# A change to a kernel

A Trainium2 kernel in raw Bass. Each change is traced through the code before it is run; then its result is given, and at the end why.

## The inputs

From the reference program:

~~~python
kernel_name = 'mk_lm_tower_d1_tok_ids256_r4_24edc1'
~~~

The reference program's inputs, by name, type and shape:

~~~text
x: int32 [64, 128]
fside_BS_t: float32 [64, 128]
L0_tok_weight: float32 [64, 256]
L0_attn_Wq: float32 [64, 512]
L0_attn_Wk: float32 [64, 512]
L0_attn_Wv: float32 [64, 512]
L0_attn_Wo: float32 [512, 64]
L0_ffn_router_w1: float32 [64, 32]
L0_ffn_router_b1: float32 [32]
L0_ffn_router_w2: float32 [32, 6]
L0_ffn_router_b2: float32 [6]
L0_ffn_expert_w1: float32 [6, 64, 64]
L0_ffn_expert_b1: float32 [6, 64]
L0_ffn_expert_w2: float32 [6, 64, 64]
L0_ffn_expert_b2: float32 [6, 64]
L0_ffn_expert_w3: float32 [6, 64, 64]
L0_ffn_expert_b3: float32 [6, 64]
~~~

## The kernel

This version passes the check below. Parts that the changes do not touch are left out, as marked.

~~~python
from contextlib import ExitStack
import concourse.bass as bass
from concourse import mybir
F32 = mybir.dt.float32
F32R = mybir.dt.float32r
BF16 = mybir.dt.bfloat16
I32 = mybir.dt.int32
ALU = mybir.AluOpType
ACT = mybir.ActivationFunctionType
AX = mybir.AxisListType
P = 128
D = 64
HEADS = 8
NV = 256
VK = NV // P
NB = 64
S = 128
E = 6
PAIRS = E // 2
EPS = 1e-5
SCALE = float(D) ** 0.5
CG = 8
NG = NV // CG
FB = 16
NF = D // FB
UG = 8
UNITS = NF * NG // UG
UPF = NG // UG
SP_DMAS, POOL_DMAS = 5, 3
GS_RING, G2_RING, BD_RING = 3, 3, 3
BD_DVE = 5
OB = 4
HEAD_ORDER = (0, 2, 4, 6, 1, 3, 5, 7)
T_BANKS = (2, 3, 4, 0)
TB = 8
STEPS = NB // TB
TOK = TB * S
HT = TOK // 2
RT = 18
LAG = 2
RING = 4
C_ID, C_IOTA, C_MASK, C_SEL, C_BM, C_ROW, C_END = 0, 128, 130, 138, 138 + 192, 334, 334 + 256
def build(nc, x_flat, x_t, consts, tab, wk, wqt, wvt, wo, rw1, rb1, rw2, rb2,
          w1, b1, w2, b2, w3, b3, out):
    vo_dram = nc.dram_tensor("vo_scratch", (NV, HEADS, D), F32, kind="Internal").ap()
    gate_dram = nc.dram_tensor("gate_scratch", (RING, E, TOK), F32, kind="Internal").ap()
    with ExitStack() as ctx:
        def sem(name):
            return ctx.enter_context(nc.semaphore(name))
        def sb(name, shape, dt=F32, where=ctx):
            return where.enter_context(nc.sbuf_tensor(name, shape, dt))
        PS = ctx.enter_context(nc.psum_tensor("PS", [P, 8, 512], F32))
# ... lines 53 to 65 left out
        BB = sb("BB", [D, 2, D], F32R)
# ... lines 67 to 88 left out
        AH = sb("AH", [P, NG, NV], F32R, att)
        BD = [sb(f"BD{i}", [P, 2, UG, CG, FB], F32R, att) for i in range(BD_RING)]
# ... lines 91 to 97 left out
        WVO = sb("WVO", [D, HEADS, D], F32, setup)
# ... lines 99 to 101 left out
        TS = sb("TS", [P, NG, 2, CG, HEADS], F32R, setup)
# ... lines 103 to 108 left out
        OH = [sb(f"OH{i}", [P, VK, TOK], BF16) for i in range(2)]
# ... lines 110 to 115 left out
        NN = sb("NN", [P, TB, 2, D])
# ... lines 117 to 119 left out
        RF = sb("RF", [P, TOK])
        RH = sb("RH", [P, TOK], F32R)
# ... lines 122 to 128 left out
        GT = [sb(f"GT{i}", [TB * E, P]) for i in range(2)]
        WB = [sb(f"WB{i}", [P, PAIRS, TOK]) for i in range(RING)]
        GG = [sb(f"GG{i}", [D, HT]) for i in range(RING)]
        GP = sb("GP", [D, HT], F32R)
        H1 = [sb(f"H1{q}", [P, TOK]) for q in range(PAIRS)]
        H2g = [sb(f"H2g{q}", [P, TOK]) for q in range(PAIRS)]
        OT = sb("OT", [P, HT])
        Y = [sb(f"Y{i}", [P, TB, D]) for i in range(2)]
# ... lines 137 to 152 left out
        x_ld = [sem(f"x_ld{i}") for i in range(2)]
        oh_b, r1_ok, r2_ok, h_ps, h_sb = (sem(n) for n in ("oh_b", "r1_ok", "r2_ok", "h_ps", "h_sb"))
        ln_dve, ln_act, ln_pool, nn_hi, nn_ready = (sem(n) for n in ("ln_dve", "ln_act", "ln_pool", "nn_hi", "nn_ready"))
        x_ps, x_sb, rh_ps, rf_sb, rh_hi, rh_ready = (sem(n) for n in ("x_ps", "x_sb", "rh_ps", "rf_sb", "rh_hi", "rh_ready"))
# ... lines 157 to 166 left out
        B_G, B_O, B_OT = 0, 4, 6
        B_H, B_X, B_L1, B_L2, B_Y = 0, 1, 3, 5, 7
        def x_load(eng, i):
            eng.dma_start(xb[i % 2][:], x_flat[:, i * TOK:(i + 1) * TOK].broadcast_to([P, TOK]))\
               .then_inc(x_ld[i % 2], 16)
        def send_unit(eng, n, mine, done):
            half = n // 2
            eng.wait_ge(gs_act, 2 * n + 2)
            eng.wait_ge(gs_dve, 2 * n + 2)
            if n == 0:
                eng.wait_ge(ah_dve, 4)
                eng.wait_ge(ah_pool, 4)
                eng.wait_ge(cnt_sb, 1)
                eng.wait_ge(vo_ready, 1)
            if half >= G2_RING and n % 2 == 0:
                eng.wait_ge(o_ps, 4 * ((half - G2_RING) // 2 + 1))
            for m in mine:
                row = (n % 2) * UG + m
                eng.dma_start(G2[half % G2_RING][row * CG:(row + 1) * CG, :, :],
                              Gs[n % GS_RING][:, m, :]).then_inc(done[n % GS_RING], 16)
        def unit_sent(eng, n):
            eng.wait_ge(sent_sp[n % GS_RING], 16 * SP_DMAS * (n // GS_RING + 1))
            eng.wait_ge(sent_pool[n % GS_RING], 16 * POOL_DMAS * (n // GS_RING + 1))
        def table_of(i):
            return Htab[:, :, i * TB:(i + 1) * TB, :].rearrange("p k b f -> p k (b f)")
        def upper(ap):
            return ap.bitcast(BF16).rearrange("p k (n two) -> p k n two", two=2)[:, :, :, 1]
        def two_banks(b):
            return PS[:, b:b + 2, :].rearrange("p b n -> p (b n)")
        def vo_slice(n):
            fg, r = divmod(n, UPF)
            return VOp[:, :, r * UG:(r + 1) * UG, fg * FB:(fg + 1) * FB].bitcast(F32)
        def contraction_after(n):
            fg, r = divmod(n, UPF)
            if fg == 0 or r not in (1, 2):
                return ()
            m = 4 * (fg - 1) + 2 * (r - 1)
            return m, m + 1
        def over(ap, n):
            return ap.unsqueeze(2).broadcast_to([ap.shape[0], ap.shape[1], n])
        def head_pair(ap, b):
            h = HEAD_ORDER[2 * b]
            return ap[:, :, :, h:h + 3:2].rearrange("p g c h -> p h g c")
        block = ctx.enter_context(nc.Block())
        @block.sync
        def _(sp):
            sp.dma_start(table[:], tab.rearrange("(k p) d -> p k d", p=P)).then_inc(ld_tab, 16)
            sp.dma_start(cst[:], consts).then_inc(ld_c, 16)
            sp.dma_start(wk_s[:], wk.rearrange("d (q m) -> d q m", m=P)).then_inc(ld_k, 16)
            sp.dma_start(wqt_s[:], wqt.rearrange("(q p) d -> p q d", p=P)).then_inc(ld_q, 16)
            sp.dma_start(r1_raw[:], rw1).then_inc(ld_r, 16)
            sp.dma_start(r2_raw[:], rw2).then_inc(ld_r, 16)
            sp.dma_start(rb1_s[:], rb1).then_inc(ld_r, 16)
            sp.dma_start(rb2_s[:], rb2.broadcast_to([P, E])).then_inc(ld_r, 16)
            sp.dma_start(w1_raw[:], w1).then_inc(ld_w1, 16)
            sp.wait_ge(vo_sb, VK)
            sp.dma_start(vo_dram.rearrange("(k p) h f -> p k (h f)", p=P), VOs[:]).then_inc(vo_st, 16)
            sp.wait_ge(vo_st, 16)
            for u in range(2):
                sp.dma_start(VOr[u * D:(u + 1) * D, :, :],
                             vo_dram.rearrange("(g c) h f -> (c h) g f", c=CG)).then_inc(vo_ld, 16)
            for n in range(UNITS):
                send_unit(sp, n, range(SP_DMAS), sent_sp)
            sp.wait_ge(o_ps, NF * 4)
            sp.wait_ge(h_tab, NF * 4 * VK)
            x_load(sp, 0)
            x_load(sp, 1)
            for i in range(STEPS + LAG):
                if i < STEPS:
                    if i + 2 < STEPS:
                        sp.wait_ge(oh_b, VK * (i + 1))
                        x_load(sp, i + 2)
                    sp.wait_ge(gt_sb, i + 1)
                    if i >= RING:
                        sp.wait_ge(wb_ld[i % RING], 32 * (i // RING))
                        sp.wait_ge(gg_ld[i % RING], 128 * (i // RING))
                    sp.dma_start(gate_dram[i % RING].rearrange("e (t k) -> t e k", k=S),
                                 GT[i % 2][:]).then_inc(gate_st[i % 2], 16)
                    sp.wait_ge(gate_st[i % 2], 16 * (i // 2 + 1))
                    if i >= RING:
                        sp.wait_ge(h2_sb, PAIRS * (i - RING + 1))
                        sp.wait_ge(gp_ready, i - RING + 1)
                    for e in range(2):
                        src = gate_dram[i % RING].rearrange("(q e) k -> e q k", e=2)[e:e + 1]
                        sp.dma_start(WB[i % RING][e * D:(e + 1) * D, :, :],
                                     src.broadcast_to([D, PAIRS, TOK])).then_inc(wb_ld[i % RING], 16)
                    if i == 0:
                        sp.wait_ge(gg_zero, RING)
                    for w in range(2):
                        for u in range(2):
                            for z in range(2):
                                sp.dma_start(
                                    GG[i % RING][32 * w + 12 * u + 6 * z:32 * w + 12 * u + 6 * z + 6, :],
                                    gate_dram[i % RING][:, u * HT:(u + 1) * HT],
                                ).then_inc(gg_ld[i % RING], 16)
                if i >= LAG:
                    s = i - LAG
                    sp.wait_ge(y_sb, s + 1)
                    sp.dma_start(out[s * TB:(s + 1) * TB].rearrange("t p f -> p t f"),
                                 Y[s % 2][:]).then_inc(y_st[s % 2], 16)
            for i in range(2):
                sp.wait_ge(y_st[i], 16 * (STEPS // 2))
        @block.gpsimd
        def _(pool):
            pool.memset(mhalf[:], -0.5).then_inc(const_ready, 1)
            pool.memset(ones_b[:], 1.0).then_inc(const_ready, 1)
            pool.memset(W2s[:], 0.0).then_inc(w2_zero, 1)
            pool.wait_ge(w2_zero, 1)
            for e in range(2):
                pool.dma_start(W2s[e * D:(e + 1) * D, :, e * D:(e + 1) * D],
                               w2.rearrange("(q e) h f -> e h q f", e=2)[e]).then_inc(ld_w2, 16)
            pool.wait_ge(ln0, 4)
            pool.tensor_scalar(lnt[:, 2, :], lnt[:, 1, :], 1.0 / D, EPS, ALU.mult, ALU.add).then_inc(ln0_pool, 1)
            pool.wait_ge(ln0_pool, 1)
            pool.wait_ge(const_ready, 2)
            pool.tensor_tensor(lnt[:, 3, :], lnt[:, 2, :], mhalf[:, 0:VK], ALU.pow).then_inc(ln0_pool, 1)
            for t in range(1, 8, 2):
                pool.wait_ge(ah_hi, t + 1)
                rows = slice(4 * t, 4 * t + 4)
                pool.tensor_tensor(AH[D:P, rows, :], As[t % 2][D:P], AH[D:P, rows, :].bitcast(F32),
                                   ALU.subtract).then_inc(ah_pool, 1)
            for n in range(UNITS):
                send_unit(pool, n, range(SP_DMAS, UG), sent_pool)
            pool.wait_ge(o_ps, NF * 4)
            pool.wait_ge(h_tab, NF * 4 * VK)
            for i in range(RING):
                pool.memset(GG[i][:], 0.0).then_inc(gg_zero, 1)
            pool.memset(cmp_[:], 0.0).then_inc(cmp_zero, 1)
            def cut(i):
                h = table_of(i)
                if i >= 1:
                    pool.wait_ge(nn_ready, max(i - 1, 1))
                    pool.wait_ge(h_ps, i)
                pool.tensor_tensor(r1[:], h, upper(h), ALU.subtract).then_inc(r1_ok, 1)
                pool.wait_ge(r1_ok, i + 1)
                pool.tensor_tensor(r2[i % 2][:], r1[:], upper(r1[:]), ALU.subtract).then_inc(r2_ok, 1)
            def normalise(i):
                pool.wait_ge(ln_dve, 4 * i + 3)
                pool.wait_ge(r2_ok, 1 if i == 0 else min(i + 2, STEPS))
                pool.tensor_scalar(st[:, 2, :], st[:, 1, :], 1.0 / D, EPS, ALU.mult, ALU.add).then_inc(ln_pool, 1)
                pool.wait_ge(ln_pool, 2 * i + 1)
                pool.tensor_tensor(st[:, 3, :], st[:, 2, :], mhalf[:], ALU.pow).then_inc(ln_pool, 1)
                pool.wait_ge(nn_hi, 2 * i + 2)
                pool.tensor_tensor(NN[:, :, 1, :], nrm[:], NNr[:].bitcast(F32), ALU.subtract).then_inc(nn_ready, 1)
            cut(0)
            normalise(0)
            cut(1)
            for i in range(STEPS):
                if i + 2 < STEPS:
                    cut(i + 2)
                if i + 1 < STEPS:
                    normalise(i + 1)
        @block.scalar
        def _(act):
            act.dma_start(xt_i[:], x_t).then_inc(ld_x, 16)
            act.dma_start(wvt_s[:], wvt.rearrange("(q p) d -> p q d", p=P)).then_inc(ld_v, 16)
            act.dma_start(wo_s[:], wo.rearrange("p (h o) -> p h o", o=D)).then_inc(ld_o, 16)
            act.dma_start(b1_s[:], b1).then_inc(ld_b, 16)
            act.dma_start(b2_s[:], b2).then_inc(ld_b, 16)
            act.dma_start(b3_s[:], b3).then_inc(ld_b, 16)
            act.dma_start(W3s[:], w3.rearrange("(q p) o -> p q o", p=P)).then_inc(ld_w3, 16)
            act.wait_ge(wvo_ps, 1)
            for odd in range(2):
                act.activation(WVO[:, odd::2, :], PS[0:D, 5 + 2 * odd, 0:4 * D].rearrange("p (h o) -> p h o", o=D),
                               ACT.Copy).then_inc(wvo_sb, 1)
            act.wait_ge(nT_ps, 1)
            act.activation(nT[:], PS[:, 6, 0:NV], ACT.Copy).then_inc(nT_sb, 1)
            for b in range(2):
                act.wait_ge(k_ps, b + 1)
                act.activation(kT[:, 2 * b:2 * b + 2, :].rearrange("p q c -> p (q c)"), PS[:, b, :], ACT.Copy)\
                   .then_inc(k_sb, 1)
            for k in range(VK):
                act.wait_ge(vo_ps, k + 1)
                act.activation(VOs[:, k, :], PS[:, 6 + k, :], ACT.Copy).then_inc(vo_sb, 1)
            for b in range(4):
                act.wait_ge(t_ps, b + 1)
                act.activation(head_pair(TS[:, :, 0], b),
                               PS[:, T_BANKS[b], :].rearrange("p (h g c) -> p h g c", h=2, c=CG), ACT.Copy)\
                   .then_inc(t_hi, 1)
            for t in range(8):
                act.wait_ge(lg_ps, t + 1)
                if t >= 2:
                    if t % 2 == 0:
                        act.wait_ge(ah_dve, t // 2)
                    else:
                        act.wait_ge(ah_pool, t // 2)
                b = 2 * (t % 2)
                act.activation(As[t % 2][:].rearrange("p g a -> p (g a)"),
                               PS[:, b:b + 2, :].rearrange("p b n -> p (b n)"), ACT.Sigmoid, scale=SCALE)\
                   .then_inc(as_ready, 1)
            def bd(n):
                if n == 0:
                    act.wait_ge(vo_ready, 1)
                if n >= BD_RING:
                    act.wait_ge(g_ps, 4 * (n - BD_RING + 1))
                for c in range(BD_DVE, CG):
                    ins = act.activation(BD[n % BD_RING][:, :, :, c, :], vo_slice(n), ACT.Copy,
                                         scale=cst[:, C_MASK + c:C_MASK + c + 1])
                ins.then_inc(bd_act, 1)
            def o_evac(m):
                act.wait_ge(o_ps, m + 1)
                if m >= 2:
                    act.wait_ge(ot_ps, m - 1)
                act.activation(O1[m % 2][:], PS[:, B_O + m % 2, :], ACT.Copy).then_inc(o_sb, 1)
            bd(0)
            bd(1)
            for n in range(UNITS):
                if n + 2 < UNITS:
                    bd(n + 2)
                if n >= GS_RING:
                    unit_sent(act, n - GS_RING)
                for j in (0, 2):
                    act.wait_ge(g_ps, 4 * n + j + 1)
                    act.activation(Gs[n % GS_RING][:, 2 * j:2 * j + 2, :].rearrange("p g a -> p (g a)"),
                                   PS[:, B_G + j, :], ACT.Copy).then_inc(gs_act, 1)
                for m in contraction_after(n):
                    o_evac(m)
            for m in range(4 * (NF - 1), 4 * NF):
                o_evac(m)
            def relu1(s, q):
                act.wait_ge(l1_ps, PAIRS * s + q + 1)
                if s >= 1:
                    act.wait_ge(l2_ps, PAIRS * (s - 1) + q + 1)
                act.activation(H1[q][:], two_banks(B_L1), ACT.Relu, bias=b1_s[:, q:q + 1]).then_inc(h1_sb, 1)
            def take_h(i):
                act.wait_ge(h_ps, i + 1)
                if i >= RING:
                    act.wait_ge(y_sb, i - RING + 1)
                act.activation(H2[i % RING][:].rearrange("p t f -> p (t f)"), PS[:, B_H, :], ACT.Copy)\
                   .then_inc(h_sb, 1)
            def squares(i):
                act.wait_ge(ln_dve, 4 * i + 2)
                act.activation(sq[:], xc[:], ACT.Square).then_inc(ln_act, 1)
            def rows_hi(i):
                act.wait_ge(ln_dve, 4 * i + 4)
                if i >= 1:
                    act.wait_ge(nn_ready, i)
                    act.wait_ge(x_ps, 2 * i)
                act.activation(NNr[:], nrm[:], ACT.Copy).then_inc(nn_hi, 1)
                act.wait_ge(nn_hi, 2 * i + 1)
                act.activation(NN[:, :, 0, :], NNr[:].bitcast(F32), ACT.Copy).then_inc(nn_hi, 1)
            act.wait_ge(ld_b, 48)
            act.wait_ge(ld_r, 64)
            take_h(0)
            squares(0)
            rows_hi(0)
            for i in range(STEPS + LAG):
                a, b, s, ahead = i < STEPS, i >= LAG, i - LAG, i + 1 < STEPS
                if a:
                    act.wait_ge(x_ps, 2 * i + 2)
                    if i >= RING:
                        act.wait_ge(l1_ps, PAIRS * (i - RING + 1))
                    act.activation(X2[i % RING][:], two_banks(B_X), ACT.Copy).then_inc(x_sb, 1)
                if ahead:
                    take_h(i + 1)
                if b:
                    relu1(s, 0)
                if ahead:
                    squares(i + 1)
                if a:
                    act.wait_ge(rh_ps, i + 1)
                    if i >= 1:
                        act.wait_ge(rh_ready, i)
                    act.activation(RF[:], two_banks(B_X), ACT.Relu, bias=rb1_s[:, 0:1]).then_inc(rf_sb, 1)
                    act.wait_ge(rf_sb, i + 1)
                    if i >= 1:
                        act.wait_ge(rl_ps, i)
                    act.activation(RH[:], RF[:], ACT.Copy).then_inc(rh_hi, 1)
                if b:
                    relu1(s, 1)
                if a:
                    act.wait_ge(rt_dve, RT * i + 3)
                    act.activation(ex[:], ex[:], ACT.Exp).then_inc(ex_act, 1)
                if b:
                    relu1(s, 2)
                if ahead:
                    rows_hi(i + 1)
                if a:
                    act.wait_ge(rt_dve, RT * i + 13)
                    act.activation(rt[:, 4, :], rt[:, 3, :], ACT.Exp, scale=-1.0).then_inc(ex_act, 1)
                if b:
                    act.wait_ge(l3_ps, s + 1)
                    act.activation(OT[:], PS[:, B_Y, :], ACT.Copy).then_inc(ot_sb, 1)
                if a:
                    act.wait_ge(gt_ps, i + 1)
                    if i >= 2:
                        act.wait_ge(gate_st[i % 2], 16 * (i // 2))
                    act.activation(GT[i % 2][:], PS[0:TB * E, B_L2, 0:P], ACT.Copy).then_inc(gt_sb, 1)
        @block.tensor
        def _(pe):
            pe.wait_ge(ld_v, 16)
            pe.wait_ge(ld_o, 16)
            for h in HEAD_ORDER:
                rows = slice(D * (h % 2), D * (h % 2) + D)
                ins = pe.matmul(PS[0:D, 5 + 2 * (h % 2), h // 2 * D:(h // 2 + 1) * D], wvt_s[rows, h // 2, :],
                                wo_s[rows, h, :], start=True, stop=True)
            ins.then_inc(wvo_ps, 1)
            pe.wait_ge(const_ready, 2)
            pe.wait_ge(wvo_sb, 2)
            def count(a):
                pe.wait_ge(oh_ready, a + 1)
                for b in range(OB):
                    for k in range(VK):
                        c = k * NB + a * OB + b
                        ins = pe.matmul(PS[:, 5, c:c + 1], OHt[:, a % 2, b, k * P:(k + 1) * P],
                                        ones_b[:, 0:1], start=True, stop=True)
                ins.then_inc(cnt_ps, 1)
            count(0)
            count(1)
            pe.wait_ge(ld_c, 16)
            pe.wait_ge(ln0, 6)
            for k in range(VK):
                ins = pe.transpose(PS[:, 6, k * P:(k + 1) * P], nn0[:, k].rearrange("p u d -> p (u d)"), ident)
            ins.then_inc(nT_ps, 1)
            pe.wait_ge(ld_k, 16)
            pe.wait_ge(nT_sb, 1)
            for q in range(4):
                ins = pe.matmul(PS[:, q // 2, (q % 2) * NV:(q % 2 + 1) * NV], wk_s[:, q, :], nT[0:D, :],
                                start=True, stop=True)
                if q % 2:
                    ins.then_inc(k_ps, 1)
            for k in range(VK):
                pe.matmul(PS[:, 6 + k, :], nT[0:D, k * P:(k + 1) * P],
                          WVO[:].rearrange("d h o -> d (h o)"), start=True, stop=True)\
                  .then_inc(vo_ps, 1)
            pe.wait_ge(ld_q, 16)
            pe.wait_ge(k_sb, 2)
            for x, h in enumerate(HEAD_ORDER):
                rows = slice(D * (h % 2), D * (h % 2) + D)
                ins = pe.matmul(PS[:, T_BANKS[x // 2], (x % 2) * NV:(x % 2 + 1) * NV], wqt_s[rows, h // 2, :],
                                kT[rows, h // 2, :], start=True, stop=True)
                if x % 2:
                    ins.then_inc(t_ps, 1)
                count(2 + x)
            for a in range(2 + HEADS, NB // OB):
                count(a)
            pe.wait_ge(sel_dve, 1)
            pe.wait_ge(ld_w3, 16)
            pe.wait_ge(vo_sb, 1)
            for q in range(PAIRS):
                ins = pe.matmul(PS[0:D, 6, 0:D], selb2[:, q, :], W3s[:, q, :], start=(q == 0), stop=(q == 2))
            ins.then_inc(bias_ps, 1)
            pe.wait_ge(nd_lo, 1)
# ... lines 510 to 555 left out
            def turn(m):
                pe.wait_ge(o_sb, m + 1)
                if m >= 2:
                    pe.wait_ge(h_tab, VK * (m - 1))
                for x in range(4):
                    ins = pe.transpose(PS[:, B_OT + m % 2, x * P:(x + 1) * P], O1[m % 2][:, x * P:(x + 1) * P], ident)
                ins.then_inc(ot_ps, 1)
# ... lines 563 to 571 left out
            turn(4 * NF - 1)
            def gather(i):
                pe.wait_ge(oh_b, VK * (i + 1))
                pe.wait_ge(r2_ok, i + 1)
                if i == 0:
                    pe.wait_ge(h_tab, NF * 4 * VK)
                if i >= 1:
                    pe.wait_ge(h_sb, i)
                parts = (upper(table_of(i)), upper(r1[:]), r2[i % 2][:])
                for t in range(TB):
                    for k in range(VK):
                        for x, part in enumerate(parts):
                            ins = pe.matmul(PS[:, B_H, t * D:(t + 1) * D], OH[i % 2][:, k, t * S:(t + 1) * S],
                                            part[:, k, t * D:(t + 1) * D], start=(k == 0 and x == 0),
                                            stop=(k == 1 and x == 2))
                ins.then_inc(h_ps, 1)
            def turn_rows(i):
                pe.wait_ge(nn_hi, 2 * i + 2)
                pe.wait_ge(nn_ready, i + 1)
                if i >= 1:
                    pe.wait_ge(rf_sb, i)
                for t in range(TB):
                    ins = pe.transpose(PS[:, B_X + t // 4, (t % 4) * P:(t % 4 + 1) * P],
                                       NN[:, t].rearrange("p u d -> p (u d)"), ident)
                    if t % 4 == 3:
                        ins.then_inc(x_ps, 1)
            def hidden(i):
                pe.wait_ge(x_sb, i + 1)
                if i == 0:
                    pe.wait_ge(w_lo, 4)
                for part, w in enumerate((R1hi, R1lo)):
                    for u in range(2):
                        ins = pe.matmul(PS[:, B_X + u, :], w[:], X2[i % RING][:, u * HT:(u + 1) * HT],
                                        start=(part == 0), stop=(part == 1), skip_group_check=True)
                ins.then_inc(rh_ps, 1)
            def router(i):
                pe.wait_ge(rh_ready, i + 1)
                if i > LAG:
                    pe.wait_ge(y_sb, i - LAG)
                elif i >= 1:
                    pe.wait_ge(rt_dve, RT * (i - 1) + 1)
                for t in range(TB):
                    ins = pe.matmul(PS[:, B_Y, t * E:(t + 1) * E], RH[:, t * P:(t + 1) * P], R2[:],
                                    start=True, stop=True)
                ins.then_inc(rl_ps, 1)
            def turn_gates(i):
                pe.wait_ge(gate_ready, i + 1)
                if i >= 1:
                    pe.wait_ge(gt_sb, i)
                if i >= LAG:
                    pe.wait_ge(h2_sb, PAIRS * (i - LAG + 1))
                pe.transpose(PS[0:TB * E, B_L2, 0:P], gate[:].rearrange("p t e -> p (t e)"), ident)\
                  .then_inc(gt_ps, 1)
            def layer1(s, q):
                if PAIRS * s + q >= 1:
                    pe.wait_ge(h1_sb, PAIRS * s + q)
                for part, w in enumerate((W1hi, W1lo)):
                    for u in range(2):
                        ins = pe.matmul(PS[:, B_L1 + u, :], w[:, q * P:(q + 1) * P],
                                        X2[s % RING][:, u * HT:(u + 1) * HT], start=(part == 0), stop=(part == 1),
                                        skip_group_check=True)
                ins.then_inc(l1_ps, 1)
            def layer2(s, q):
                pe.wait_ge(h1_sb, PAIRS * s + q + 1)
                if s == 0 and q == 0:
                    pe.wait_ge(ld_w2, 32)
                if q == 0:
                    pe.wait_ge(gt_sb, min(s + LAG, STEPS))
                if PAIRS * s + q >= 1:
                    pe.wait_ge(h2_sb, PAIRS * s + q)
                for u in range(2):
                    ins = pe.matmul(PS[:, B_L2 + u, :], W2s[:, q, :], H1[q][:, u * HT:(u + 1) * HT],
                                    start=True, stop=True)
                ins.then_inc(l2_ps, 1)
            def layer3(s):
                pe.wait_ge(gp_ready, s + 1)
                if s >= 1:
                    pe.wait_ge(y_sb, s)
                if s + LAG < STEPS:
                    pe.wait_ge(rt_dve, RT * (s + LAG) + 1)
                pe.matmul(PS[:, B_Y, :], BB[:].rearrange("p u o -> p (u o)"), GP[:], start=True, stop=False,
                          skip_group_check=True)
                for q in range(PAIRS):
                    pe.wait_ge(h2_sb, PAIRS * s + q + 1)
                    for u in range(2):
                        ins = pe.matmul(PS[u * D:(u + 1) * D, B_Y, :], W3s[:, q, :], H2g[q][:, u * HT:(u + 1) * HT],
                                        start=False, stop=(q == PAIRS - 1), skip_group_check=True)
                ins.then_inc(l3_ps, 1)
            def turn_out(s):
                pe.wait_ge(ot_sb, s + 1)
                for j in range(4):
                    ins = pe.transpose(PS[:, B_Y, j * P:(j + 1) * P], OT[:, j * P:(j + 1) * P], ident)
                ins.then_inc(y_ps, 1)
            gather(0)
            turn_rows(0)
            gather(1)
            for i in range(STEPS + LAG):
                a, b, s, ahead = i < STEPS, i >= LAG, i - LAG, i + 1 < STEPS
                if b:
                    layer1(s, 0)
                if a:
                    hidden(i)
                if b:
                    layer1(s, 1)
                    layer2(s, 0)
                if a:
                    router(i)
                if b:
                    layer1(s, 2)
                    layer2(s, 1)
                    layer2(s, 2)
                if i + 2 < STEPS:
                    gather(i + 2)
                if b:
                    layer3(s)
                if ahead:
                    turn_rows(i + 1)
                if a:
                    turn_gates(i)
                if b:
                    turn_out(s)
        @block.vector
        def _(dve):
            dve.wait_ge(ld_tab, 16)
            dve.tensor_reduce(lnt[:, 0, :], table[:], AX.X, ALU.add).then_inc(ln0, 1)
            dve.wait_ge(ln0, 1)
            dve.scalar_tensor_tensor(out=xc0[:], in0=lnt[:, 0, :].unsqueeze(2).broadcast_to([P, VK, D]),
                                     scalar=-1.0 / D, in1=table[:], op0=ALU.mult, op1=ALU.add).then_inc(ln0, 1)
            dve.wait_ge(ln0, 2)
            dve.tensor_tensor(sq0[:], xc0[:], xc0[:], ALU.mult).then_inc(ln0, 1)
            dve.wait_ge(ln0, 3)
            dve.tensor_reduce(lnt[:, 1, :], sq0[:], AX.X, ALU.add).then_inc(ln0, 1)
            dve.wait_ge(ld_c, 16)
            dve.wait_ge(ld_x, 16)
            dve.tensor_copy(iota_b[:], cst[:, C_ROW:C_ROW + NV]).then_inc(x_f, 1)
            dve.tensor_copy(xt_f[:], xt_i[:]).then_inc(x_f, 1)
            dve.wait_ge(x_f, 2)
            def one_hots(a):
                if a >= 2:
                    dve.wait_ge(cnt_ps, a - 1)
                for b in range(OB):
                    ins = dve.tensor_scalar(OHt[:, a % 2, b, :], iota_b[:], xt_f[:, OB * a + b:OB * a + b + 1],
                                            None, ALU.is_equal)
                ins.then_inc(oh_ready, 1)
            one_hots(0)
            one_hots(1)
            dve.wait_ge(ln0_pool, 2)
            for u in range(2):
                dve.tensor_tensor(nn0[:, :, u, :], xc0[:], lnt[:, 3, :].unsqueeze(2).broadcast_to([P, VK, D]),
                                  ALU.mult).then_inc(ln0, 1)
            dve.wait_ge(nT_sb, 1)
            dve.tensor_copy(NDhi[:], nT[:]).then_inc(nd_hi, 1)
            dve.wait_ge(nd_hi, 1)
            dve.tensor_tensor(NDlo[:], nT[:], NDhi[:].bitcast(F32), ALU.subtract).then_inc(nd_lo, 1)
            for a in range(2, NB // OB - 4):
                one_hots(a)
            dve.wait_ge(ld_b, 48)
            for q in range(PAIRS):
                ins = dve.tensor_scalar(selb2[:, q, :], cst[:, C_SEL + q * D:C_SEL + (q + 1) * D], b2_s[:, q:q + 1],
                                        None, ALU.mult)
            ins.then_inc(sel_dve, 1)
            dve.tensor_scalar(nb2_s[:], b2_s[:], -1.0, None, ALU.mult).then_inc(sel_dve, 1)
            for b in range(4):
                dve.wait_ge(t_hi, b + 1)
                v = head_pair(TS[D:P, :, 0], b)
                dve.tensor_tensor(v, PS[D:P, T_BANKS[b], :].rearrange("p (h g c) -> p h g c", h=2, c=CG),
                                  v.bitcast(F32), ALU.subtract).then_inc(t_lo, 1)
                one_hots(NB // OB - 4 + b)
            dve.wait_ge(t_lo, 4)
            for x in range(2):
                g = slice(x * NG // 2, (x + 1) * NG // 2)
                dve.tensor_copy(TS[:, g, 1], TS[:, g, 0].bitcast(F32)).then_inc(t_dup, 1)
            dve.wait_ge(cnt_ps, NB // OB)
            dve.tensor_copy(cnt[:].rearrange("p k b -> p (k b)"), PS[:, 5, 0:VK * NB]).then_inc(cnt_sb, 1)
            for t in range(8):
# ... lines 747 to 759 left out
            def bd(n):
                if n == 0:
                    dve.wait_ge(vo_ready, 1)
                if n >= BD_RING:
                    dve.wait_ge(g_ps, 4 * (n - BD_RING + 1))
                for c in range(BD_DVE):
                    ins = dve.tensor_scalar(BD[n % BD_RING][:, :, :, c, :], vo_slice(n),
                                            cst[:, C_MASK + c:C_MASK + c + 1], None, ALU.mult)
                ins.then_inc(bd_dve, 1)
# ... lines 769 to 826 left out
            for m in range(4 * (NF - 1) - 1, 4 * NF):
                table_rows(m)
            def one_hot_ids(i):
                dve.wait_ge(x_ld[i % 2], 16 * (i // 2 + 1))
                if i >= 2:
                    dve.wait_ge(h_ps, i - 1)
                for k in range(VK):
                    dve.tensor_scalar(OH[i % 2][:, k, :], xb[i % 2][:], cst[:, C_IOTA + k:C_IOTA + k + 1], None,
                                      ALU.is_equal).then_inc(oh_b, 1)
            def centre(i):
                dve.wait_ge(h_sb, i + 1)
                dve.tensor_reduce(st[:, 0, :], H2[i % RING][:], AX.X, ALU.add).then_inc(ln_dve, 1)
                dve.wait_ge(ln_dve, 4 * i + 1)
                dve.scalar_tensor_tensor(out=xc[:], in0=over(st[:, 0, :], D), scalar=-1.0 / D,
                                         in1=H2[i % RING][:], op0=ALU.mult, op1=ALU.add).then_inc(ln_dve, 1)
            def variance(i):
                dve.wait_ge(ln_act, i + 1)
                dve.tensor_reduce(st[:, 1, :], sq[:], AX.X, ALU.add).then_inc(ln_dve, 1)
            def normalise(i):
                dve.wait_ge(ln_pool, 2 * i + 2)
                if i >= 1:
                    dve.wait_ge(nn_ready, i)
                dve.tensor_tensor(nrm[:], xc[:], over(st[:, 3, :], D), ALU.mult).then_inc(ln_dve, 1)
            def gate2(s, q):
                dve.wait_ge(l2_ps, PAIRS * s + q + 1)
                if q == 0:
                    dve.wait_ge(wb_ld[s % RING], 32 * (s // RING + 1))
                if s >= 1 and q == 0:
                    dve.wait_ge(l3_ps, s)
                dve.scalar_tensor_tensor(out=H2g[q][:], in0=two_banks(B_L2), scalar=nb2_s[:, q:q + 1],
                                         in1=WB[s % RING][:, q, :], op0=ALU.max, op1=ALU.mult).then_inc(h2_sb, 1)
            def hidden_lo(i):
                dve.wait_ge(rh_hi, i + 1)
                dve.tensor_tensor(RH[D:P, :], RF[D:P, :], RH[D:P, :].bitcast(F32), ALU.subtract)\
                   .then_inc(rh_ready, 1)
            def gate_parts(s):
                dve.wait_ge(gg_ld[s % RING], 128 * (s // RING + 1))
                if s >= 1:
                    dve.wait_ge(l3_ps, s)
                dve.tensor_copy(GP[:], GG[s % RING][:]).then_inc(gp_hi, 1)
                dve.wait_ge(gp_hi, s + 1)
                dve.tensor_tensor(GP[32:D], GG[s % RING][32:D], GP[32:D].bitcast(F32), ALU.subtract)\
                   .then_inc(gp_ready, 1)
            def then(ins, n):
                ins.then_inc(rt_dve, 1)
                dve.wait_ge(rt_dve, n)
            def rank_experts(i):
                n = RT * i
                if i == 0:
                    dve.wait_ge(cmp_zero, 1)
                dve.wait_ge(rl_ps, i + 1)
                then(dve.tensor_tensor(lg[:], PS[:, B_Y, 0:TB * E].rearrange("p (t e) -> p t e", e=E),
                                       rb2_s[:].unsqueeze(1).broadcast_to([P, TB, E]), ALU.add), n + 1)
                then(dve.tensor_reduce(rt[:, 0, :], lg[:], AX.X, ALU.max), n + 2)
                then(dve.tensor_tensor(ex[:], lg[:], over(rt[:, 0, :], E), ALU.subtract), n + 3)
                for e in range(E):
                    if e > 0:
                        last = dve.tensor_tensor(cmp_[:, :, e, 0:e], lg[:, :, 0:e], over(lg[:, :, e], e), ALU.is_ge)
                    if e < E - 1:
                        last = dve.tensor_tensor(cmp_[:, :, e, e + 1:E], lg[:, :, e + 1:E],
                                                 over(lg[:, :, e], E - 1 - e), ALU.is_gt)
                then(last, n + 4)
                then(dve.tensor_reduce(rank[:], cmp_[:], AX.X, ALU.add), n + 5)
                then(dve.tensor_scalar(m0[:], rank[:], 0.0, None, ALU.is_equal), n + 6)
                then(dve.tensor_scalar(m1[:], rank[:], 1.0, None, ALU.is_equal), n + 7)
                then(dve.tensor_tensor(sg[:], m0[:], m1[:], ALU.subtract), n + 8)
            def two_best(i):
                n = RT * i
                dve.wait_ge(ex_act, 2 * i + 1)
                then(dve.tensor_reduce(rt[:, 1, :], ex[:], AX.X, ALU.add), n + 9)
                then(dve.tensor_tensor(ps_[:], ex[:], sg[:], ALU.mult), n + 10)
                then(dve.tensor_reduce(rt[:, 2, :], ps_[:], AX.X, ALU.add), n + 11)
                then(dve.reciprocal(rt[:, 5, :], rt[:, 1, :]), n + 12)
                then(dve.tensor_tensor(rt[:, 3, :], rt[:, 2, :], rt[:, 5, :], ALU.mult), n + 13)
            def gates(i):
                n = RT * i
                dve.wait_ge(ex_act, 2 * i + 2)
                then(dve.tensor_scalar(rt[:, 6, :], rt[:, 4, :], 1.0, None, ALU.add), n + 14)
                then(dve.reciprocal(rt[:, 7, :], rt[:, 6, :]), n + 15)
                then(dve.tensor_tensor(rt[:, 5, :], rt[:, 4, :], rt[:, 7, :], ALU.mult), n + 16)
                then(dve.tensor_tensor(g0[:], m0[:], over(rt[:, 7, :], E), ALU.mult), n + 17)
                then(dve.tensor_tensor(g1[:], m1[:], over(rt[:, 5, :], E), ALU.mult), n + 18)
                if i >= 1:
                    dve.wait_ge(gt_ps, i)
                dve.tensor_tensor(gate[:], g0[:], g1[:], ALU.add).then_inc(gate_ready, 1)
            def result(s):
                dve.wait_ge(y_ps, s + 1)
                if s >= 2:
                    dve.wait_ge(y_st[s % 2], 16 * (s // 2))
                dve.tensor_tensor(Y[s % 2][:].rearrange("p (u j) o -> p u j o", u=2),
                                  PS[:, B_Y, :].rearrange("p (j u o) -> p u j o", u=2, o=D),
                                  H2[s % RING][:].rearrange("p (u j) o -> p u j o", u=2), ALU.add).then_inc(y_sb, 1)
            one_hot_ids(0)
            one_hot_ids(1)
            dve.wait_ge(sel_dve, 2)
            centre(0)
            variance(0)
            normalise(0)
            for i in range(STEPS + LAG):
                a, b, s, ahead = i < STEPS, i >= LAG, i - LAG, i + 1 < STEPS
                if ahead:
                    centre(i + 1)
                if a:
                    hidden_lo(i)
                if b:
                    gate2(s, 0)
                    gate_parts(s)
                if ahead:
                    variance(i + 1)
                if a:
                    rank_experts(i)
                if b:
                    gate2(s, 1)
                if ahead:
                    normalise(i + 1)
                if a:
                    two_best(i)
                if i + 2 < STEPS:
                    one_hot_ids(i + 2)
                if b:
                    gate2(s, 2)
                if a:
                    gates(i)
                if b:
                    result(s)
_NAMES = ("x_flat", "x_t", "consts", "tab", "wk", "wqt", "wvt", "wo", "rw1", "rb1", "rw2", "rb2",
          "w1", "b1", "w2", "b2", "w3", "b3")
def shape_constants():
    import numpy as np
    c = np.zeros((P, C_END), np.float32)
    p = np.arange(P)
    c[:, C_ID:C_ID + P] = np.eye(P)
    for k in range(VK):
        c[:, C_IOTA + k] = p + k * P
    c[p, C_MASK + (p // HEADS) % CG] = 1
    for w in range(2):
        for u in range(2):
            for z in range(2):
                for e in range(E):
                    row = 32 * w + 12 * u + 6 * z + e
                    c[(e % 2) * D:(e % 2 + 1) * D, C_SEL + (e // 2) * D + row] = 1
                    c[row, C_BM + 2 * z + u] = 1
    c[:, C_ROW:C_ROW + NV] = np.arange(NV)
    return c
def kernel(x, fside_BS_t, L0_tok_weight, L0_attn_Wq, L0_attn_Wk, L0_attn_Wv, L0_attn_Wo,
           L0_ffn_router_w1, L0_ffn_router_b1, L0_ffn_router_w2, L0_ffn_router_b2,
           L0_ffn_expert_w1, L0_ffn_expert_b1, L0_ffn_expert_w2, L0_ffn_expert_b2,
           L0_ffn_expert_w3, L0_ffn_expert_b3):
    import numpy as np
    from concourse import bacc
    from concourse.bass_utils import run_bass_kernel_spmd
    x = np.asarray(x)
    head_rows = {n: np.asarray(w).reshape(D, D, HEADS).transpose(2, 1, 0).reshape(HEADS * D, D)
                 for n, w in (("q", L0_attn_Wq), ("v", L0_attn_Wv))}
    wo = np.asarray(L0_attn_Wo).reshape(D, HEADS * D)
    b3_rows = np.zeros((D, D), np.asarray(L0_ffn_expert_b3).dtype)
    for w in range(2):
        for k in range(4):
            b3_rows[32 * w + 6 * k:32 * w + 6 * k + E] = np.asarray(L0_ffn_expert_b3)
    w1 = np.asarray(L0_ffn_expert_w1).transpose(1, 0, 2).reshape(D, E * D)
    arrays = {
        "x_flat": x.reshape(1, NB * S),
        "x_t": x.T,
        "consts": shape_constants(),
        "tab": np.asarray(L0_tok_weight).T,
        "wk": np.asarray(L0_attn_Wk).reshape(D, D, HEADS).transpose(0, 2, 1).reshape(D, HEADS * D),
        "wqt": np.concatenate([head_rows["q"]] * 2, axis=1),
        "wvt": head_rows["v"],
        "wo": np.concatenate([wo, wo]),
        "rw1": np.tile(np.asarray(L0_ffn_router_w1), (2, 4)),
        "rb1": np.tile(np.asarray(L0_ffn_router_b1), 4).reshape(P, 1),
        "rw2": np.tile(np.asarray(L0_ffn_router_w2), (4, 1)),
        "rb2": np.asarray(L0_ffn_router_b2).reshape(1, E),
        "w1": np.concatenate([w1, w1]),
        "b1": np.asarray(L0_ffn_expert_b1).reshape(PAIRS, P).T,
        "w2": np.asarray(L0_ffn_expert_w2),
        "b2": np.asarray(L0_ffn_expert_b2).reshape(PAIRS, P).T,
        "w3": np.asarray(L0_ffn_expert_w3).reshape(E * D, D),
        "b3": b3_rows,
    }
    nc = bacc.Bacc("TRN2", target_bir_lowering=False, num_devices=1)
    args = []
    for name in _NAMES:
        arrays[name] = np.ascontiguousarray(arrays[name])
        args.append(nc.dram_tensor(name, arrays[name].shape, mybir.dt.from_np(arrays[name].dtype),
                                   kind="ExternalInput").ap())
    out = nc.dram_tensor("h_out", (NB, S, D), F32, kind="ExternalOutput").ap()
# ... lines 1014 to 1017 left out
~~~

## The check

Each version is built for the chip and then run in the instruction-level simulator with its race detector on. The run must end, and the outputs must be finite and agree with the reference within bounds. A version can fail by a data race, a semaphore race, a deadlock, NaN or inf, wrong values, a read of memory that it has not written, or a refusal by the build. The simulator fills memory that was never written with NaN and refuses most reads of bytes that still belong to an earlier tile.

## Change 1, to the kernel above

~~~diff
--- before.py
+++ after.py
@@ -231,11 +231,13 @@
             sp.wait_ge(h_tab, NF * 4 * VK)
             x_load(sp, 0)
             x_load(sp, 1)
+            sp.wait_ge(oh_b, VK)
+            x_load(sp, 2)
             for i in range(STEPS + LAG):
                 if i < STEPS:
-                    if i + 2 < STEPS:
-                        sp.wait_ge(oh_b, VK * (i + 1))
-                        x_load(sp, i + 2)
+                    if i + 3 < STEPS:
+                        sp.wait_ge(oh_b, VK * (i + 2))
+                        x_load(sp, i + 3)
                     sp.wait_ge(gt_sb, i + 1)
                     if i >= RING:
                         sp.wait_ge(wb_ld[i % RING], 32 * (i // RING))
@@ -311,11 +313,11 @@
             cut(0)
             normalise(0)
             cut(1)
-            for i in range(STEPS):
+            cut(2)
+            for i in range(1, STEPS):
+                normalise(i)
                 if i + 2 < STEPS:
                     cut(i + 2)
-                if i + 1 < STEPS:
-                    normalise(i + 1)
         @block.scalar
         def _(act):
             act.dma_start(xt_i[:], x_t).then_inc(ld_x, 16)
@@ -419,10 +421,6 @@
                     act.activation(X2[i % RING][:], two_banks(B_X), ACT.Copy).then_inc(x_sb, 1)
                 if ahead:
                     take_h(i + 1)
-                if b:
-                    relu1(s, 0)
-                if ahead:
-                    squares(i + 1)
                 if a:
                     act.wait_ge(rh_ps, i + 1)
                     if i >= 1:
@@ -432,6 +430,8 @@
                     if i >= 1:
                         act.wait_ge(rl_ps, i)
                     act.activation(RH[:], RF[:], ACT.Copy).then_inc(rh_hi, 1)
+                if ahead:
+                    squares(i + 1)
                 if b:
                     relu1(s, 1)
                 if a:
@@ -444,6 +444,8 @@
                 if a:
                     act.wait_ge(rt_dve, RT * i + 13)
                     act.activation(rt[:, 4, :], rt[:, 3, :], ACT.Exp, scale=-1.0).then_inc(ex_act, 1)
+                if 0 <= s + 1 < STEPS:
+                    relu1(s + 1, 0)
                 if b:
                     act.wait_ge(l3_ps, s + 1)
                     act.activation(OT[:], PS[:, B_Y, :], ACT.Copy).then_inc(ot_sb, 1)
@@ -667,21 +669,21 @@
             gather(1)
             for i in range(STEPS + LAG):
                 a, b, s, ahead = i < STEPS, i >= LAG, i - LAG, i + 1 < STEPS
-                if b:
-                    layer1(s, 0)
                 if a:
                     hidden(i)
                 if b:
                     layer1(s, 1)
                     layer2(s, 0)
+                if i + 2 < STEPS:
+                    gather(i + 2)
                 if a:
                     router(i)
                 if b:
                     layer1(s, 2)
                     layer2(s, 1)
                     layer2(s, 2)
-                if i + 2 < STEPS:
-                    gather(i + 2)
+                if 0 <= s + 1 < STEPS:
+                    layer1(s + 1, 0)
                 if b:
                     layer3(s)
                 if ahead:
@@ -922,15 +924,16 @@
             centre(0)
             variance(0)
             normalise(0)
+            one_hot_ids(2)
             for i in range(STEPS + LAG):
                 a, b, s, ahead = i < STEPS, i >= LAG, i - LAG, i + 1 < STEPS
                 if ahead:
                     centre(i + 1)
-                if a:
-                    hidden_lo(i)
                 if b:
                     gate2(s, 0)
                     gate_parts(s)
+                if a:
+                    hidden_lo(i)
                 if ahead:
                     variance(i + 1)
                 if a:
@@ -941,8 +944,8 @@
                     normalise(i + 1)
                 if a:
                     two_best(i)
-                if i + 2 < STEPS:
-                    one_hot_ids(i + 2)
+                if i + 3 < STEPS:
+                    one_hot_ids(i + 3)
                 if b:
                     gate2(s, 2)
                 if a:
~~~

### Trace

1. The hunks, in order. STEPS = 8, LAG = 2, RING = 4, VK = 2, PAIRS = 3.
 - SP: `x_load(sp, 2)` hoisted behind `oh_b >= VK`; the loop loads `i + 3` behind `oh_b >= VK * (i + 2)`. Touches xb[2], x_ld[2].
 - Pool: `cut(2)` hoisted, loop from 1 as `normalise(i)`, then `cut(i + 2)`. Touches r1, r2, st, NN.
 - ACT: `relu1(s, 0)` leaves the loop head and `squares(i + 1)` moves behind the RH copy.
 - ACT: `relu1(s + 1, 0)` is added before the OT copy. Touches H1[0], banks 3 and 4, h1_sb.
 - PE: `layer1(s, 0)` is removed from the head, `gather(i + 2)` moves before `router(i)`, `layer1(s + 1, 0)` is added before `layer3(s)`. Touches banks 0, 3, 4.
 - DVE: `one_hot_ids(2)` in the prologue, `hidden_lo(i)` after `gate_parts(s)`, loop one-hots now `i + 3`. Touches OH, RH.

2. xb and x_ld. Can load 2 overwrite xb[0] while it is read? `one_hot_ids(0)` gives oh_b = 2, and load 2 waits for 2. In the loop, i = 0: load 3 into xb[1] waits for oh_b 4, meaning `one_hot_ids(1)` is done. i = 4: load 7 waits for 12, meaning ids 5 is done, the last reader of xb[1]. The loop stops at i = 4, so loads 0 to 7 are each issued once. Can two loads share an x_ld count? Load i+2 is issued only after ids i is complete, and that had waited for load i's full 16·(i//2+1). The Trainium skill's DMA page warns about two transfers in flight on one semaphore; here they never overlap.

3. OH. `one_hot_ids(2)` writes OH[0] and waits for x_ld[0] >= 32 and `h_ps >= 1`, so gather(0) has finished. In trip 0, ids 3 writes OH[1] behind h_ps 2, after gather(1). In trip 4, ids 7 waits for h_ps 6, after gather(5). gather(2) waits for oh_b 6, which the prologue supplies. The slot reuse holds at depth two although the producer runs one step earlier.

4. Pool order. Before: cut0, norm0, cut1, cut2, norm1, cut3, norm2, and so on. After: cut0, norm0, cut1, cut2, norm1, cut3, norm2. The sequences are identical through norm6, norm7; norm1 waits for r2_ok 3 and has it from cut2. Nothing changes on this queue.

5. gather before router. gather(i + 2) needs oh_b 2(i+3), r2_ok i+3 and h_sb i+2. Trip 0: oh_b 6 from the prologue; r2_ok 3 from cut(2), which needs nn_ready 1 and h_ps 2; h_sb 2 from take_h(1), which stands on ACT before RF(0). Trip 3: gather(5) needs oh_b 12 from ids 5 in DVE trip 2; cut(5) needs nn_ready 4 from normalise(3), fed by rows_hi(3) in ACT trip 2; take_h(4) needs y_sb 1, from result(0) in DVE trip 2. None depends on router(i). Bank 0 is free, because h_sb i+2 covers the copy of gather(i+1). r1 is rewritten only after h_ps reaches i+2.

6. layer1(s + 1, 0) inputs. The helper has no x_sb wait, so is X2 present? At i = 1 it reads X2[0]; PE has passed `pe.wait_ge(x_sb, 2)` in hidden(1). At i = 8 it reads X2[3] for s+1 = 7; x_sb 8 was passed in hidden(7). It was first used at i = 2 and is now at i = 1; hidden(0) waits for w_lo 4. The lines making W1hi/W1lo are left out, but that wait still precedes their first use and layer1 never had another. Overwrite: ACT trip 4 writes X2[0] after l1_ps 3, all of layer1(0, ·). In trip 8 there is no further X2 write.

7. Banks 3 and 4, and counters. PE order stays (0,0), (0,1), (0,2), (1,0)…, so l1_ps counts match. At i = 2, layer1(1,0) waits for h1_sb 3, meaning relu1(0,2) has finished reading the banks. ACT order is relu1(0,0) in trip 1, then (0,1), (0,2), (1,0) in trip 2, also unchanged in sequence. Trips 1 to 8 cover q = 0 for s = 0 to 7, and trip 9 is excluded by `s + 1 < STEPS`. H1[0] reuse: relu1(1,0) waits for l2_ps 1, layer2(0,0), which PE issues earlier in the same trip.

8. Does ACT's later relu1 make a cycle? PE trip 2 starts layer1(0,1) with h1_sb 1, from ACT trip 1, where relu1(0,0) follows the exp waiting for rt_dve 18+13. That needs router(1), before layer1(0,0) on PE. Middle trip i = 5, s = 3: relu1(4,0) needs layer1(4,0), which needs h1_sb 12 (relu1(3,2), earlier on ACT) and follows layer2(3,2), needing h2_sb 11. gate2(3,1) supplies it after rank_experts(5), which needs only router(5). layer3(3) then waits for h2_sb 12; gate2(3,2) follows two_best(5) and ids 8, which is absent. two_best(5) needs ex_act 11, from the exp after relu1(3,1). No edge returns to layer3. The OT copy follows relu1(4,0), and PE issues layer1(4,0) before layer3(3): matching order.

9. squares and hidden_lo. squares(i + 1) sits behind RH(i), whose wait is rl_ps i, router of the earlier trip. DVE reaches variance(i + 1) after centre, gate2(s,0), gate_parts and hidden_lo(i). gate2(s,0) needs l2_ps 3s+1, and layer2(s,0) stands before gather and router on PE; its gt_sb i comes from ACT trip i−1. gate_parts needs gg_ld from SP trip s, two trips back. hidden_lo needs rh_hi, then router proceeds. sq: centre(i+1) is issued after variance(i), and squares waits for ln_dve 4(i+1)+2, so the old sums are read. RF(i+1) still waits for rh_ready i+1, and H2g/GP writes keep their l3_ps waits.

10. Could SP starve ids i+3? SP trip i needs only gt_sb i, y_sb i−2 and older counts to reach x_load(i + 3); in trip 4 the last load follows y_sb 2 from DVE trip 3. The oh_b 12 it needs came in DVE trip 2. No cycle.

11. Bank 7. router(i) keeps y_sb i−2 or rt_dve 18(i−1)+1, layer3 keeps rt_dve 18i+1, and bank 5's turn_gates keeps h2_sb 3(i−1). The moved layer1 does not touch either bank. No operand, shape or allocation is new, and arithmetic within each value is unchanged.

12. Weighing: lines for contract, kernel, mixture_weights, table_rows and unit are partly left out, none of them altered. The riskiest new access is layer1(0,0) one trip earlier on X2[0] and banks 3–4, closed by `pe.wait_ge(x_sb, i + 1)` in hidden(1) and the h1_sb wait afterwards. No race or cycle was found, so a pass is forecast.

Verdict before the run: it passes the check (chance of passing: 93 in 100).

### Result

The version passed the check.

## Why change 1 passed

A near version deadlocked:

~~~text
DeadlockException: Deadlock detected!
simulate(): machine quiescent with 18 timeline(s) still parked — deadlock:
  Core 0: DVE waits for SP, SP waits for ACT, ACT waits for PE, PE waits for DVE.
  Core 0: DVE is stuck at I-3421 (EventSemaphore, just before kernel.py:834): x_ld1 (Sem164) is 16 and must be >= 32. SP I-208 (DMACopy, kernel.py:170) would add 16, but comes 11 instructions after I-194, where SP is stuck; 2 more instructions would add to it.
  Core 0: SP is stuck at I-194 (DMACopy, kernel.py:243): gt_sb (Sem186) is 0 and must be >= 1. ACT I-834 (Activation, kernel.py
~~~

From that version to this one:

~~~diff
--- before.py
+++ after.py
@@ -232,9 +232,11 @@
             x_load(sp, 0)
             x_load(sp, 1)
+            sp.wait_ge(oh_b, VK)
+            x_load(sp, 2)
             for i in range(STEPS + LAG):
                 if i < STEPS:
-                    if i + 2 < STEPS:
-                        sp.wait_ge(oh_b, VK * (i + 1))
-                        x_load(sp, i + 2)
+                    if i + 3 < STEPS:
+                        sp.wait_ge(oh_b, VK * (i + 2))
+                        x_load(sp, i + 3)
                     sp.wait_ge(gt_sb, i + 1)
                     if i >= RING:
~~~

The easiest place to break is the one-hot stage moved a trip earlier. In DVE trip 0 `one_hot_ids(3)` stands before `gates(0)` and waits for `x_ld[1]` >= 16 * (3 // 2 + 1) = 32, so load 3 must not depend on trip 0's gates. SP now issues `x_load(sp, i + 3)` above `sp.wait_ge(gt_sb, i + 1)`, behind `oh_b` >= 4, which the prologue's `one_hot_ids(1)` supplies. Generally, the newest gate count that load i+3 follows is the `gt_sb` i wait of the previous trip, and `gates(i - 1)` precedes `one_hot_ids(i + 3)` on DVE; the previous trip's `y_sb` i−2 wait, where there is one, is met by `result(i - 3)` in DVE trip i−1.

The near version loads only `i + 2` per trip. Load 3 then falls in SP trip 1, below trip 0's `gt_sb` wait. The message shows it: `x_ld1` is 16 and must be >= 32, SP I-208 would add 16 but comes after I-194, where `gt_sb` is 0 and must be >= 1. That count needs ACT's GT copy, behind `gt_ps` from `turn_gates(0)`, which needs `gate_ready` from `gates(0)`, behind the stuck `one_hot_ids(3)`. The PE link to DVE is likely `gate_ready`; the message does not print it.

The deciding rule comes from the code and the message: each queue stops at its wait, so an increment placed after that wait cannot release it.

On a chip. No chip run of this version is shown, and a pass in the simulator leaves that open.

The trace in hindsight. The forecast was right. Step 10 decided it: SP reaches `x_load` of trip i after `gt_sb` i, `y_sb` i−2 and older counts only, and the last load's `oh_b` 12 comes from `one_hot_ids(5)` in DVE trip 2. Step 2 adds that load 3 needs only `oh_b` 4. One detail of step 1 is false: it says that the hoisted load touches xb[2] and x_ld[2], but `x_load` indexes both with `i % 2`, so load 2 uses xb[0] and x_ld[0], as step 2 then assumes. Step 12 named `layer1(0, 0)` on X2[0] as the riskiest access, while the near run broke at the input load; step 10 had closed that place briefly, without writing out the chain through `gates(0)`. The result settles the cycle doubts of steps 5, 8, 9 and 10 for the simulator. Step 6 noted that the lines making W1hi and W1lo are left out and leaned on the kept `w_lo` wait.

To carry over. When a consumer on one queue is moved a trip earlier, check that its producer on the other queue also moves above every wait that depends on work the consumer's queue does later; trace trip 0 with the real counts.
